# A change to a kernel

A Trainium2 kernel in raw Bass. Each change is traced through the code before it is run; then its result is given, and at the end why.

## The inputs

From the reference program:

~~~python
kernel_name = 'mk_gps_d1_gnn_r8_0c1124'
~~~

The reference program's inputs, by name, type and shape:

~~~text
x: float32 [2500, 512]
src: int32 [80000]
dst: int32 [80000]
L0_gnn_W_e: float32 [8, 512, 64]
L0_gnn_W_r: float32 [8, 512, 64]
L0_gnn_a: float32 [8, 320]
L0_mix_W_in: float32 [512, 512]
L0_mix_b_in: float32 [512]
L0_mix_Wq: float32 [64, 32]
L0_mix_Wk: float32 [64, 32]
L0_mix_Wv: float32 [64, 64]
L0_mix_W_out: float32 [512, 512]
L0_mix_b_out: float32 [512]
L0_ffn_gate_w: float32 [8, 512]
L0_ffn_w1: float32 [8, 256, 512]
L0_ffn_w2: float32 [8, 512, 256]
L0_ffn_w3: float32 [8, 256, 512]
L0_ffn_sw1: float32 [256, 512]
L0_ffn_sw2: float32 [512, 256]
~~~

## The kernel

This version passes the check below. Parts that the changes do not touch are left out, as marked.

~~~python
import concourse.bass as bass
from concourse import mybir
from contextlib import ExitStack
F32 = mybir.dt.float32
BF16 = mybir.dt.bfloat16
I32 = mybir.dt.int32
ALU = mybir.AluOpType
ACT = mybir.ActivationFunctionType
AX = mybir.AxisListType
N, E, F, HEADS, D = 2500, 80000, 512, 8, 64
SLICE, EXPERTS, INNER = 32, 8, 256
P = 128
L = 125
NB = N // L
KF = F // P
GROUP = 2
GE = GROUP * P
CHUNKS = P // HEADS
STRIP = P // KF
MAX_GROUPS = (E + NB * (GE - 1)) // GE
PIECE_GROUPS = -(-MAX_GROUPS // CHUNKS)
GROUPS = PIECE_GROUPS * CHUNKS
ST = GROUPS * GROUP
EP = ST * P
PIECE = EP // CHUNKS
PT = PIECE // P
ROW_BITS = P.bit_length() - 1
# ... lines 28 to 42 left out
EW = F + HEADS
BIG = 1e38
SMALLEST = 1e-15
def linker(eng, sem, base=0):
    count = [0]
    def link(ins):
        count[0] += 1
        ins.then_inc(sem, 1)
        eng.wait_ge(sem, base + count[0])
    link.count = count
    return link
def DS(start, size):
    return bass.ds(start, size)
def at_least(eng, sem, value):
    if value > 0:
        eng.wait_ge(sem, value)
def in_turns(turns, steps, bufs):
    groups = turns * bufs
    for n in range(groups + max(behind for behind, _ in steps)):
        for behind, step in steps:
            if behind <= n < groups + behind:
                step(n - behind, (n - behind) % bufs, (n - behind) // bufs)
def make_constants(nc, sb):
    c = {
        "row": sb("iota_row", [P, P], F32), "col": sb("iota_col", [P, 1], F32),
# ... lines 68 to 73 left out
def clear_semaphores(nc, sems):
    with nc.Block() as block:
        @block.gpsimd
        def _(pool):
            first, last = sems[0].num, sems[-1].num
            assert [one.num for one in sems] == list(range(first, last + 1))
            pool.sem_clear(range(first, last + 1))
def sort_and_project(nc, a, const, edge, vectors, group_block, merged, x_sb, space, tab_v, tab_e, tab_parts, parts, parts_in, local_ids):
    ident, ones, eps, row, rowb, identb, tri, col = (const[k] for k in ("ident", "ones", "eps", "row", "rowb", "identb", "tri", "col"))
    with ExitStack() as ctx:
        def sb(name, shape, dt=F32):
            return ctx.enter_context(nc.sbuf_tensor(name, shape, dt))
        def ps(name, shape):
            return ctx.enter_context(nc.psum_tensor(name, shape, F32))
        sems = []
        def sem(name):
            sems.append(ctx.enter_context(nc.semaphore(name)))
            return sems[-1]
        taken = [0]
        def of_space(size, dt=F32):
# ... lines 94 to 101 left out
        WIDE = ROW_SETS * P
# ... lines 103 to 117 left out
        row_parts = [of_space(PARTS * EW // 2)[0:L, :].bitcast(BF16).rearrange("p (s c) -> p s c", s=PARTS) for h in range(2)]
# ... lines 119 to 121 left out
        block_row = late[:, 5 * WIDE // 2:5 * WIDE // 2 + GROUPS]
# ... lines 123 to 126 left out
        qt_all, kt_all = sb("qt_all", [P, 2, N]), sb("kt_all", [P, 2, N])
        flat_q, flat_k = (one[:, :, :].rearrange("p g n -> p (g n)") for one in (qt_all, kt_all))
        w_in_t = flat_q[:, 0:KF * F].rearrange("p (c f) -> p c f", c=KF)
        w_in = flat_k[:, 0:KF * F].rearrange("p (k f) -> p k f", k=KF)
        product = [one[:, KF * F:2 * KF * F].rearrange("p (h k d) -> p h k d", k=KF, h=HEADS) for one in (flat_q, flat_k)]
        wqk2, wv2 = sb("wqk2", [P, 4 * SLICE]), sb("wv2", [P, 2 * D])
        b_in_col, b_out_row = sb("b_in_col", [P, KF]), sb("b_out_row", [1, F])
        bq_row, bk_col, bv_col = sb("bq_row", [1, HEADS * SLICE]), sb("bk_col", [P, 2]), sb("bv_col", [P, KF])
        w_node, term = sb("w_node", [P, KF, 2 * HEADS]), sb("term", [P, 3, KF, HEADS])
# ... lines 136 to 142 stand in the diff
        q_raw, q_exp = [sb(f"q_raw{h}", [L, HEADS * SLICE]) for h in range(2)], sb("q_exp", [L, HEADS, SLICE])
        q_max, q_sum, q_inv = sb("q_max", [L, HEADS]), sb("q_sum", [L, HEADS]), sb("q_inv", [L, HEADS])
        q_soft = [sb(f"q_soft{h}", [L, HEADS * SLICE]) for h in range(2)]
# ... lines 146 to 152 stand in the diff
        of_even, of_odd = sb("of_even", [P, P]), sb("of_odd", [P, P])
        limit = sb("limit", [P, NB])
        below, below_sum = sb("below", [P, 2, NB, ROW_SETS]), sb("below_sum", [P, 2, NB])
        head_count, tail_count = sb("head_count", [P, NB]), sb("tail_count", [P, NB + 1])
# ... lines 157 to 164 left out
        corner, head_weight = vectors["corner"], vectors["head_weight"]
        vectors_in = sem("vectors_in")
        ps_plain, ps_mirror = ps("ps_plain", [P, 1024]), ps("ps_mirror", [P, 512])
        ps_hr, ps_he, ps_xt, ps_qk, ps_sq = (ps(f"ps_{n}", [P, F]) for n in ("hr", "he", "xt", "qk", "sq"))
# ... lines 169 to 174 stand in the diff
        product_set, term_set, weights_set, var_set, dev_set = (sem(n) for n in ("product_set", "term_set", "weights_set", "var_set", "dev_set"))
        rows_sorted, rows_reversed, lanes_turned, mirror_kept = (sem(n) for n in ("rows_sorted", "rows_reversed", "lanes_turned", "mirror_kept"))
        lanes_sorted, rows_turned, upper_kept = (sem(n) for n in ("lanes_sorted", "rows_turned", "upper_kept"))
        below_set, below_counted, spread_set, spread_done = (sem(n) for n in ("below_set", "below_counted", "spread_set", "spread_done"))
        pick_set, keys_picked, map_done, merged_out = (sem(n) for n in ("pick_set", "keys_picked", "map_done", "merged_out"))
        xn_set, xt_done, xt_kept, hr_done, hr_kept, he_done, he_kept = (sem(n) for n in ("xn_set", "xt_done", "xt_kept", "hr_done", "hr_kept", "he_done", "he_kept"))
# ... lines 181 to 189 left out
        block = block_ctx.enter_context(nc.Block())
        MERGES = SORT_BITS - ROW_BITS
        AHEAD = 3
        TILES_A_PART = NB // X_PARTS
# ... lines 194 to 201 left out
        def _(sp):
# ... lines 203 to 205 left out
            for i in range(X_PARTS):
                at = slice(i * TILES_A_PART, (i + 1) * TILES_A_PART)
                sp.dma_start(x_sb[:, at, :], x_rows[:, at, :]).then_inc(x_in[i], 16)
# ... lines 209 to 215 left out
            for t in range(NB):
                sp.wait_ge(he_kept, t + 1)
                sp.dma_start(tab_e[cols(t), :], row_e[0:L, t % 2, :]).then_inc(rows_out[t % 2], 16)
                sp.wait_ge(u_set, t + 1)
                sp.dma_start(tab_v[cols(t), :], row_v[t % 2][0:L, :]).then_inc(rows_out[t % 2], 16)
# ... lines 221 to 236 left out
        def _(pool):
            g_ = nc.gpsimd
            g_.memset(wqk2[:, :], 0.0)
            g_.memset(wv2[:, :], 0.0).then_inc(zeroed, 1)
            g_.iota(row[:, :], pattern=[[1, P]], base=0, channel_multiplier=0, allow_small_or_imprecise_dtypes=True).then_inc(iotas_ready, 1)
            g_.iota(col[:, :], pattern=[[1, 1]], base=0, channel_multiplier=1, allow_small_or_imprecise_dtypes=True).then_inc(iotas_ready, 1)
            g_.memset(ones[:, :], 1.0).then_inc(consts_ready, 1)
            g_.memset(eps[:, :], 1e-5)
            g_.iota(parity_i[:, :], pattern=[[1, 1]], base=0, channel_multiplier=1).then_inc(iotas_ready, 1)
            g_.iota(row_iota[:, :], pattern=[[P, ROW_SETS]], base=0, channel_multiplier=1, allow_small_or_imprecise_dtypes=True).then_inc(iotas_ready, 1)
            g_.iota(v_iota[:, :], pattern=[[V_ROWS, V_SETS]], base=0, channel_multiplier=1, allow_small_or_imprecise_dtypes=True).then_inc(iotas_ready, 1)
            g_.iota(head_row_i[:, :], pattern=[[1, 1]], base=0, channel_multiplier=1).then_inc(iotas_ready, 1)
            g_.iota(head_col[:, :, :], pattern=[[-2, 2], [1, P // SLICE], [0, SLICE]], base=0, channel_multiplier=0,
# ... lines 250 to 255 stand in the diff
            g_.tensor_scalar(half_prd, a_row[:, :, 4, :], 0.5, None, ALU.mult).then_inc(square_link, 1)
            pool.wait_ge(fold_kept, 2)
            pool.wait_ge(w_e_in, 16)
            g_.tensor_tensor(product[0], w_e, a_part(0), ALU.mult).then_inc(product_set, 1)
            g_.tensor_tensor(product[1], w_e, a_part(1), ALU.mult).then_inc(product_set, 1)
            pool.wait_ge(w_r_in, 16)
            pool.wait_ge(term_set, 1)
            g_.tensor_tensor(product[0], w_r, a_part(2), ALU.mult).then_inc(product_set, 1)
            pool.wait_ge(square_link, 1)
            def in_place_order(one):
                return one.rearrange("p (h c r) -> p h c r", h=HEADS, c=KF)
            def square(t):
                h_r = row_v[t % 2][0:L, 0:F].rearrange("p (c h r) -> p h c r", c=KF, h=HEADS)
# ... lines 269 to 271 left out
                g_.tensor_tensor(in_place_order(squares[0:L, t % 2, :]), h_r, h_r, ALU.mult).then_inc(square_link, 1)
                pool.wait_ge(square_link, t + 2)
                flat = squares[0:L, t % 2, :].rearrange("p (h d) -> p h d", h=HEADS)
                g_.tensor_tensor(flat, flat, half_prd[0:L, :, :], ALU.mult).then_inc(squares_set, 1)
            def subtract(t, part):
                if part == 0:
# ... lines 278 to 280 left out
                    g_.tensor_tensor(rest[0:L, t % 2, :], row_v[t % 2][0:L, 0:F], row_parts[t % 2][:, 0, 0:F], ALU.subtract).then_inc(rest1_set, 1)
                else:
                    pool.wait_ge(part1_set, t + 1)
                    g_.tensor_tensor(rest[0:L, t % 2, :], rest[0:L, t % 2, :], row_parts[t % 2][:, 1, 0:F], ALU.subtract).then_inc(rest2_set, 1)
# ... lines 285 to 291 left out
        def _(dve):
# ... lines 293 to 300 left out
            rows = [late[:, h * WIDE:(h + 1) * WIDE] for h in range(2)]
# ... lines 302 to 418 left out
                v.scalar_tensor_tensor(edge["local"][:, :].rearrange("p (v j) -> p v j", j=GROUP), block_row[:, :].unsqueeze(2).broadcast_to([P, GROUPS, GROUP]),
                                       -float(L), source.rearrange("p (v j) -> p v j", j=GROUP), ALU.mult, ALU.add).then_inc(map_done, 1)
# ... lines 421 to 541 left out
        def _(pe):
# ... lines 543 to 556 left out
            for c in range(KF):
                half = c % 2 * D
# ... lines 559 to 567 left out
            def turn_lanes(m):
                at, sets = m % 2 * ROW_BITS % 2, sets_of(m)
# ... lines 570 to 732 left out
        def _(act):
# ... lines 734 to 736 left out
            for h in range(2):
                act.dma_start(wqk2[h * D:(h + 1) * D, h * SLICE:(h + 1) * SLICE], a["L0_mix_Wq"]).then_inc(mix_in, 16)
                act.dma_start(wqk2[h * D:(h + 1) * D, (2 + h) * SLICE:(3 + h) * SLICE], a["L0_mix_Wk"]).then_inc(mix_in, 16)
                act.dma_start(wv2[h * D:(h + 1) * D, h * D:(h + 1) * D], a["L0_mix_Wv"]).then_inc(mix_in, 16)
            act.dma_start(b_in_col[:, :], a["L0_mix_b_in"].rearrange("(k p) -> p k", p=P), allow_slow_non_contiguous=True).then_inc(mix_in, 16)
            act.dma_start(a_row, a["L0_gnn_a"].rearrange("h (c d) -> h c d", d=D).partition_broadcast(P)).then_inc(a_in, 16)
# ... lines 743 to 746 left out
            for c in range(KF):
                act.wait_ge(w_in_turned, c + 1)
                sc.copy(w_in_t[:, c, :], banks[c][:, :]).then_inc(w_in_kept, 1)
# ... lines 750 to 754 left out
            sc.copy(bv_col[:, :], ps_sq[:, 260:264]).then_inc(fold_kept, 1)
# ... lines 756 to 759 left out
            def reverse_rows(m):
                sets, at = sets_of(m), m % 2 * ROW_BITS % 2
                first = ROW_SETS - 1 if last_merge(m) else 0
                act.wait_ge(rows_sorted, m + 1)
                sc.copy(backward[:, first:sets, :], by_row[at][:, first:sets, ::-1]).then_inc(rows_reversed, 1)
            def keep_mirror(m):
# ... lines 766 to 770 left out
                else:
                    half = sets_of(m) * P // 2
                    ins = sc.copy(mirror[:, 0:half], ps_mirror[:, 0:half])
                ins.then_inc(mirror_kept, 1)
            def keep_upper(m):
                sets = sets_of(m)
                act.wait_ge(rows_turned, m + 1)
                sc.copy(upper[:, 0:sets, :], ps_back[:, 0:sets * P].rearrange("p (a x) -> p a x", x=P)[:, :, P // 2:P]).then_inc(upper_kept, 1)
            def keep_x(t):
# ... lines 780 to 782 left out
                sc.copy(xn_t[t % 2][:, :, :], ps_xt[:, 0:KF * L].rearrange("p (k n) -> p k n", k=KF)).then_inc(xt_kept, 1)
            def keep_q(t):
                act.wait_ge(qt_done, t + 1)
                sc.copy(qt_all[:, :, cols(t)], ps_sq[:, 256:256 + 2 * L].rearrange("p (g n) -> p g n", g=2)).then_inc(qt_kept, 1)
# ... lines 787 to 789 left out
            def part(t, n):
# ... lines 791 to 793 left out
                sc.copy(row_parts[t % 2][:, n, 0:F], source_row).then_inc(kept, 1)
# ... lines 795 to 801 left out
            sc.activation(deviation[:, :], moments[:, :, 1], ACT.Sqrt, bias=eps[0:L, 0:1]).then_inc(dev_set, 1)
            keep_x(0)
            for t in range(NB):
# ... lines 805 to 808 left out
                sc.copy(row_v[t % 2][0:L, 0:F].rearrange("p (c h r) -> p h c r", c=KF, h=HEADS),
# ... lines 810 to 812 left out
                    keep_q(t - 2)
                if t < MAP and n % 2 == 0:
                    reverse_rows(n // 2)
                if t >= 1:
# ... lines 817 to 823 stand in the diff
                    keep_upper(n // 2)
                if t >= 1:
                    part(t - 1, 2)
                act.wait_ge(s_done, t + 1)
                if t >= 2:
                    act.wait_ge(u_set, t - 1)
                sc.copy(row_s[t % 2][:, :], ps_sq[0:L, 0:2 * HEADS]).then_inc(s_kept, 1)
# ... lines 831 to 833 left out
                sc.copy(q_raw[t % 2][:, :], ps_qk[0:L, 0:256])
                for g in range(2):
                    ins = sc.activation(kt_all[:, g, cols(t)], ps_qk[:, 256 + g * L:256 + (g + 1) * L], ACT.Identity, bias=bk_col[:, g:g + 1])
# ... lines 837 to 845 left out
            size = N // X_PARTS
# ... lines 847 to 850 left out
            for t in range(NB):
# ... lines 852 to 856 left out
                sc.copy(k_rows[t % 2][:, :], (ps_xt, ps_qk)[t % 2][0:L, 0:2 * P]).then_inc(k_kept, 1)
            for g in range(2):
                act.wait_ge(kxn_turned, g + 1)
                sc.copy(kxn_t[:, g, :, :].rearrange("p k n -> p (k n)"), ps_plain[:, g * F:(g + 1) * F]).then_inc(kxn_kept, 1)
# ... lines 861 to 864 left out
            sc.copy(kvw[:, 1, :], ps_he[:, :]).then_inc(kvw_kept, 1)
        block_ctx.close()
        clear_semaphores(nc, sems)
def score_edges(nc, a, const, edge, vectors, group_block, tab_v, parts, parts_in, scores, merged, keys, keys_in, local_ids):
    ident, row, col = const["ident"], const["row"], const["col"]
    BUFS, RING, TURN = 3, 6, 12
    ID_GROUPS, ID_SETS = 4, 3
    PAIRS, MARKS, SET = 4, 2, P // (GROUP * HEADS)
    assert GROUPS % SET == 0 and SET % 2 == 0
    TURNS = GROUPS // TURN
    assert TURNS * TURN == GROUPS and GROUP == 2 and ID_GROUPS * ID_SETS == TURN
    HALF = EW // 2
    with ExitStack() as ctx:
        def sb(name, shape, dt=F32):
            return ctx.enter_context(nc.sbuf_tensor(name, shape, dt))
        def ps(name, shape, dt=F32):
            return ctx.enter_context(nc.psum_tensor(name, shape, dt))
        def sem(name):
            return ctx.enter_context(nc.semaphore(name))
        def sbs(name, shape, dt=F32):
            return [sb(f"{name}{h}", shape, dt) for h in range(BUFS)]
        rows = [sb(f"rows_v{q}", [P, GROUP, EW]) for q in range(RING)]
# ... lines 887 to 899 left out
        z_set, summed = sem("z_set"), sem("summed")
# ... lines 901 to 903 left out
        gathered = [sem(f"gathered{h}") for h in range(RING)]
        score_out = [sem(f"score_out{h}") for h in range(BUFS)]
# ... lines 906 to 915 left out
        def _(sp):
            for h in range(HEADS):
                rows_of_head = slice(h * CHUNKS, (h + 1) * CHUNKS)
                sp.dma_start(keys[rows_of_head, 1:PIECE + 1], merged[1:1 + EP, :].rearrange("(c x) o -> c (x o)", c=CHUNKS)).then_inc(keys_in, 16)
                sp.dma_start(keys[rows_of_head, 0:1], merged[0:EP, :].rearrange("(c x) o -> c (x o)", c=CHUNKS)[:, 0:1],
                             allow_slow_non_contiguous=True).then_inc(keys_in, 16)
                sp.dma_start(keys[rows_of_head, PIECE + 1:PIECE + 2], merged[2:2 + EP, :].rearrange("(c x) o -> c (x o)", c=CHUNKS)[:, PIECE - 1:PIECE],
                             allow_slow_non_contiguous=True).then_inc(keys_in, 16)
            for n in range(GROUPS // 2):
                u = use_of(n)
                sp.wait_ge(score_kept, u + 1)
                for c in range(KF):
                    sp.dma_start(scores[c * HEADS:(c + 1) * HEADS, n * 2 * GE:(n + 1) * 2 * GE],
                                 score[u % BUFS][c * STRIP:c * STRIP + HEADS, :]).then_inc(score_out[u % BUFS], 16)
# ... lines 930 to 936 left out
            for u in range(USES, USES + BUFS):
                sp.wait_ge(score_out[u % BUFS], 16 * stores_before(u))
        @block.gpsimd
        def _(pool):
            for n in range(GROUPS):
                q = n % RING
                if n >= RING:
                    pool.wait_ge(collected, n - RING + 1)
                for j in range(GROUP):
                    tile = n * GROUP + j
                    nc.gpsimd.indirect_dma_start(rows[q][:, j, :], None, tab_v,
                                                 bass.IndirectOffsetOnAxis(ap=edge["dst"][:, tile:tile + 1], axis=0)).then_inc(gathered[q], 16)
        @block.vector
        def _(dve):
            v = nc.vector
            def locate(n, q, turn):
                if n % 2 == 0:
# ... lines 954 to 956 left out
                    v.tensor_scalar(onehot_t[n // 2 % MARKS][:, :, :, :].rearrange("p i j e -> p (i j e)"), ids[q // ID_GROUPS][:, x:x + 2 * GE], col[0:L, 0:1], None, ALU.is_equal).then_inc(located, 1)
            def differ(n, q, turn, j):
# ... lines 959 to 961 left out
                v.tensor_tensor(w[q % RING][:, j, :].rearrange("p (a b) -> p a b", a=2), rows[q % RING][:, j, :].rearrange("p (a b) -> p a b", a=2),
                                ps_u[j][:, :, 0:HALF], ALU.subtract).then_inc(differed, 1)
# ... lines 964 to 976 left out
        def _(pe):
# ... lines 978 to 999 left out
            def add_heads(n, q, turn):
                if n % 2 == 1:
# ... lines 1002 to 1008 left out
                    ins.then_inc(summed, 1)
                if n % SET == SET - 1:
# ... lines 1011 to 1014 left out
                    nc.tensor.transpose(ps_heads[u % 2][:, 0:P], terms[k % 2][:, :, :].rearrange("p h t -> p (h t)"), ident[:, :]).then_inc(summed, 1)
            in_turns(TURNS, ((2, expand_first), (2, expand_second), (7, add_heads), (3, transpose)), TURN)
        @block.scalar
        def _(act):
            sc = nc.scalar
            def fetch_ids(n, q, turn):
                if q % ID_GROUPS == 0:
                    at_least(act, located, (n - TURN + ID_GROUPS) // 2)
                    act.dma_start(ids[q // ID_GROUPS][:, :], local_ids[DS(n, ID_GROUPS), :].rearrange("g x -> (g x)").partition_broadcast(L)).then_inc(ids_in[q // ID_GROUPS], 16)
            def magnitudes(n, q, turn):
                h = n // 2 % PAIRS
                at_least(act, turned, n + 1)
                if n // 2 >= PAIRS:
                    act.wait_ge(summed, use_of(n // 2 - PAIRS) + 1)
                sc.activation(w_abs[h][:, :, n % 2, :], ps_w[:, :, :], ACT.Abs).then_inc(abs_set, 1)
            def collect(n, q, turn):
                if n >= 2 * SET:
                    act.wait_ge(summed, use_of_terms(n // SET - 2) + 1)
                t = n % SET * GROUP
                sc.copy(terms[n // SET % 2][:, :, t:t + GROUP].rearrange("p h t -> p t h"), w[q % RING][:, :, F:EW]).then_inc(collected, 1)
            def keep_use(u, width):
                act.wait_ge(summed, u + 1)
                at_least(act, score_out[u % BUFS], 16 * stores_before(u))
                sc.copy(score[u % BUFS][:, 0:width], ps_heads[u % 2][:, 0:width]).then_inc(score_kept, 1)
            def keep_scores(n, q, turn):
                if n % 2 == 1:
                    keep_use(use_of(n // 2), 2 * GE)
# ... lines 1042 to 1048 stand in the diff
        def sem(name):
            return ctx.enter_context(nc.semaphore(name))
        reset = sb("reset", [P, PIECE + 1])
        alpha, from_right, in_last = sb("alpha", [P, PIECE]), sb("from_right", [P, PIECE]), sb("in_last", [P, PIECE], BF16)
        in_first = keys[:, 0:PIECE].bitcast(F32)
        lowest = sb("lowest", [P, 1])
        score_parts = (alpha[:, :], from_right[:, :], from_left, weights.rearrange("p c i h -> p (c i h)"))
        ends = sb("ends", [P, 4])
        pieces = sb("pieces", [HEADS, CHUNKS, 4])
        state = sb("state", [HEADS, CHUNKS, 2])
        carries, carry_p = sb("carries", [HEADS, CHUNKS, 2]), sb("carry_p", [P, 2])
        BATCH = 4
        batches = [(i, min(BATCH, PT - i)) for i in range(0, PT, BATCH)]
        STRETCH = 4 * BATCH
        stretches = [(i * P, min(i + STRETCH, PT) * P) for i in range(0, PT, STRETCH)]
        ps_t = [ctx.enter_context(nc.psum_tensor(f"ps_weight_t{h}", [P, BATCH, P], F32)) for h in range(2)]
        scores_in = [sem(f"scores_in{k}") for k in range(KF + 1)]
        first_added = sem("first_part_added")
        link_s, ends_set, ends_out, pieces_in = sem("softmax_link"), sem("ends_set"), sem("ends_out"), sem("pieces_in")
# ... lines 1068 to 1072 left out
        def _(sp):
            for k, part in enumerate(score_parts):
                sp.dma_start(part, scores[k * HEADS:(k + 1) * HEADS, :].rearrange("h (c x) -> (h c) x", c=CHUNKS)).then_inc(scores_in[k], 16)
            sp.wait_ge(first_added, 1)
            sp.dma_start(score_parts[1], scores[KF * HEADS:(KF + 1) * HEADS, :].rearrange("h (c x) -> (h c) x", c=CHUNKS)).then_inc(scores_in[KF], 16)
            sp.wait_ge(ends_set, 1)
            sp.dma_start(carry[0:P, :], ends[:, :]).then_inc(ends_out, 16)
            sp.wait_ge(ends_out, 16)
            sp.dma_start(pieces[:, :, :], carry[0:P, :].rearrange("(h c) k -> h c k", c=CHUNKS)).then_inc(pieces_in, 16)
            sp.wait_ge(carries_set, 1)
            sp.dma_start(carry[P:2 * P, 0:2].rearrange("(h c) k -> h c k", c=CHUNKS), carries[:, :, :]).then_inc(carries_out, 16)
            sp.wait_ge(carries_out, 16)
            sp.dma_start(carry_p[:, :], carry[P:2 * P, 0:2]).then_inc(carry_in, 16)
        @block.vector
        def _(dve):
            v = nc.vector
            link = linker(dve, link_s)
            dve.wait_ge(keys_in, 16 * 3 * HEADS)
# ... lines 1091 to 1097 left out
            v.tensor_copy(ends[:, 2:3], in_first[:, PIECE - 1:PIECE])
# ... lines 1099 to 1108 left out
            v.tensor_tensor_scan(from_left[:, :], reset[:, 0:PIECE], alpha[:, :], -BIG, ALU.add, ALU.max)
            link(v.tensor_tensor_scan(from_right[:, ::-1], reset[:, 1:PIECE + 1][:, ::-1], alpha[:, ::-1], -BIG, ALU.add, ALU.max))
            v.tensor_copy(ends[:, 0:1], from_left[:, PIECE - 1:PIECE])
            link(v.tensor_copy(ends[:, 1:2], from_right[:, 0:1]))
            dve.sem_inc(ends_set, 1)
            link(v.tensor_tensor(from_right[:, :], from_left[:, :], from_right[:, :], ALU.max))
            dve.wait_ge(pieces_in, 16)
            v.tensor_tensor_scan(state[:, :, 0], pieces[:, :, 2], pieces[:, :, 0], -BIG, ALU.add, ALU.max)
            v.tensor_tensor_scan(state[:, ::-1, 1], pieces[:, ::-1, 3], pieces[:, ::-1, 1], -BIG, ALU.add, ALU.max)
# ... lines 1118 to 1124 stand in the diff
                link(v.scalar_tensor_tensor(from_right[:, at], in_first[:, at], carry_p[:, 0:1], from_right[:, at], ALU.add, ALU.max))
                link(v.scalar_tensor_tensor(from_right[:, at], in_last[:, at], carry_p[:, 1:2], from_right[:, at], ALU.add, ALU.max))
                v.tensor_tensor(alpha[:, at], alpha[:, at], from_right[:, at], ALU.subtract).then_inc(shifted, 1)
            v.memset(sums[:, :, :], 0.0)
        @block.scalar
        def _(act):
            for n, (begin, end) in enumerate(stretches):
                act.wait_ge(shifted, n + 1)
                nc.scalar.activation(alpha[:, begin:end], alpha[:, begin:end], ACT.Exp).then_inc(exped, 1)
                for b, (i, size) in enumerate(batches):
                    if begin <= i * P < end:
                        act.wait_ge(turned[b % 2], b // 2 + 1)
                        for x in range(size):
                            ins = nc.scalar.copy(weights[:, :, i + x, :], ps_t[b % 2][:, x, :].rearrange("p (h c) -> p c h", h=HEADS))
                        ins.then_inc(kept[b % 2], 1)
        @block.tensor
        def _(pe):
            for b, (i, size) in enumerate(batches):
                pe.wait_ge(exped, i // STRETCH + 1)
                if b >= 2:
                    pe.wait_ge(kept[b % 2], b // 2)
# ... lines 1146 to 1174 stand in the diff
        def _(pool):
            for n in range(GROUPS):
                q = n % RING
                if n >= RING:
                    pool.wait_ge(messages_set, n - RING + 1)
                for j in range(GROUP):
                    tile = n * GROUP + j
                    nc.gpsimd.indirect_dma_start(rows[q][:, j, :], None, tab_e,
                                                 bass.IndirectOffsetOnAxis(ap=edge["dst"][:, tile:tile + 1], axis=0)).then_inc(gathered[q], 16)
# ... lines 1184 to 1236 stand in the diff
    NC = NB // CHUNK
    STAGED = 4
    HG = EXPERTS + INNER
    LOW = 14
    LISTED_AT = 1
    HALF_BITS = 6
    assert NC * CHUNK == NB
    with ExitStack() as ctx:
        def sb(name, shape, dt=F32):
            return ctx.enter_context(nc.sbuf_tensor(name, shape, dt))
        def ps(name, shape):
            return ctx.enter_context(nc.psum_tensor(name, shape, F32))
        def sem(name):
            return ctx.enter_context(nc.semaphore(name))
        rest = raw_space[:, 0:STAGED * F]
        staged = [rest[0:L, h * F:(h + 1) * F] for h in range(STAGED)]
        in_place = rest[0:L, 0:NB * P // 2].bitcast(BF16).rearrange("p (t x) -> p t x", t=NB)
        in_tile = idle[0][0:L, 0:NB * TOKEN_TILES].rearrange("p (t c) -> p t c", t=NB)
        halves_in_tile = idle[1][0:L, 0:NB * TOKEN_TILES].bitcast(BF16).rearrange("p (t i c) -> p t i c", t=NB, i=2)
# ... lines 1256 to 1259 left out
        inverse = sb("inverse", [L, NB * HEADS])
# ... lines 1261 to 1292 left out
        def _(sp):
            sp.dma_start(ffn["gate_up"][:, :, :], a["gate_up"]).then_inc(s["gate_up_in"], 16)
            sp.dma_start(ffn["shared_down"][:, :, :], a["shared_down"]).then_inc(s["shared_in"], 16)
            for k in range(KF):
                sp.dma_start(ffn["up"][:, k, :, :], a["up"][:, k, :, :]).then_inc(experts_in, 16)
            sp.wait_ge(s["sums_used"], NC)
            for e in range(0, EXPERTS, EXPERTS // 2):
                sp.dma_start(ffn["down"][:, e:e + EXPERTS // 2, :, :], a["down"][:, e:e + EXPERTS // 2, :, :]).then_inc(experts_in, 16)
            sp.wait_ge(s["shared_in"], 16)
        @block.gpsimd
        def _(pool):
# ... lines 1304 to 1306 left out
            for n in range(NB):
                pool.wait_ge(s["staged_set"], n + 1)
                nc.gpsimd.dma_start(tab_x[n * L:(n + 1) * L, :], staged[n % STAGED]).then_inc(xn2_out[n % STAGED], 16)
            for t in range(NB):
                pool.wait_ge(s["y_added"], t + 1)
                nc.gpsimd.dma_start(tab_r[t * L:(t + 1) * L, :], x_sb[:, t, :]).then_inc(residual_out, 16)
            for q in range(STAGED):
                pool.wait_ge(xn2_out[q], 16 * (NB // STAGED))
        @block.vector
# ... lines 1316 to 1333 stand in the diff
                link(ins)
                for t in tiles(c):
                    ins = v.bn_aggr(moments[:, t, :], stats[:, t, :])
                ins.then_inc(s["var"], 1)
            def normalize(c):
                dve.wait_ge(s["dev"], c + 1)
                link(v.reciprocal(rstd[:, c * CHUNK:(c + 1) * CHUNK], deviation[:, c * CHUNK:(c + 1) * CHUNK]))
                for t in tiles(c):
# ... lines 1342 to 1344 left out
                    v.tensor_scalar(staged[t % STAGED], x_sb[:, t, :], moments[:, t, 0:1], rstd[:, t:t + 1], ALU.subtract, ALU.mult).then_inc(s["staged_set"], 1)
            share_out(0)
            add_up(0)
# ... lines 1348 to 1410 left out
            for t in range(NB):
                dve.wait_ge(s["y_done"], t + 1)
                v.tensor_tensor(x_sb[:, t, :], ps_y[t % 2][0:L, :], x_sb[:, t, :], ALU.add).then_inc(s["y_added"], 1)
# ... lines 1414 to 1473 left out
        def _(act):
            sc = nc.scalar
            def deviate(c):
                act.wait_ge(s["var"], c + 1)
                at = slice(c * CHUNK, (c + 1) * CHUNK)
# ... lines 1479 to 1489 left out
            def gelu(t):
                act.wait_ge(s["hg_kept"], t + 1)
                one = hid(t)[:, EXPERTS:HG]
# ... lines 1493 to 1514 left out
def run_experts(nc, const, ffn, tokens, tab_x, tab_r, residual_out, experts_in, out):
    ident = const["ident"]
    LAST = TOKEN_TILES - 1
    with ExitStack() as ctx:
        def sb(name, shape, dt=F32):
            return ctx.enter_context(nc.sbuf_tensor(name, shape, dt))
        def ps(name):
            return ctx.enter_context(nc.psum_tensor(name, [P, F], F32))
        def sem(name):
            return ctx.enter_context(nc.semaphore(name))
        rows, residual = sb("token_rows", [P, F]), sb("residual", [P, F])
# ... lines 1526 to 1532 left out
        def _(pool):
            for t in range(TOKEN_TILES + 3):
# ... lines 1535 to 1541 left out
                if 2 <= t <= TOKEN_TILES + 1:
                    nc.gpsimd.indirect_dma_start(residual[:, :], None, tab_r, bass.IndirectOffsetOnAxis(ap=tokens["id"][:, t - 2:t - 1], axis=0)).then_inc(s["residual_in"], 16)
                if t >= 3:
                    nc.gpsimd.indirect_dma_start(out, bass.IndirectOffsetOnAxis(ap=tokens["place"][:, t - 3:t - 2], axis=0), y[:, :], None,
                                                 bounds_check=N - 1, oob_is_err=False).then_inc(s["y_out"], 16)
            pool.wait_ge(s["y_out"], 16 * TOKEN_TILES)
        @block.vector
        def _(dve):
# ... lines 1550 to 1552 left out
            def activate(t):
                dve.wait_ge(s["tanh_set"], t + 1)
                v.scalar_tensor_tensor(gate[:, :], gate[:, :], 1.0, ps_up[:, 0:INNER], ALU.add, ALU.mult).then_inc(s["gated"], 1)
                dve.wait_ge(s["gated"], t + 1)
                dve.wait_ge(s["h_turned"], t + 1)
                v.scalar_tensor_tensor(hidden[:, :], ps_up[:, INNER:2 * INNER], 0.5, gate[:, :], ALU.mult, ALU.mult).then_inc(s["hidden_set"], 1)
# ... lines 1559 to 1572 left out
        def _(pe):
# ... lines 1574 to 1576 left out
            def turn(t):
                pe.wait_ge(s["gathered"], t * 16 + 16)
# ... lines 1579 to 1603 left out
            pe.wait_ge(experts_in, 16 * (KF + 2))
# ... lines 1605 to 1617 left out
        def _(act):
# ... lines 1619 to 1621 left out
            def keep_x(t):
                act.wait_ge(s["turned"], t + 2)
                act.wait_ge(s["up_done"], t + 1)
                sc.copy(x_t[:, :, :].rearrange("p k n -> p (k n)"), ps_t[:, :]).then_inc(s["kept"], 1)
            def tanh(t):
                act.wait_ge(s["up_done"], t + 2)
                act.wait_ge(s["hidden_set"], t + 1)
                sc.activation(gate[:, :], ps_up[:, 0:INNER], ACT.Tanh, scale=0.5).then_inc(s["tanh_set"], 1)
            def keep_hidden(t):
                act.wait_ge(s["h_turned"], t + 2)
                act.wait_ge(s["y_done"], t + 1)
                sc.copy(hidden_t[:, :, :].rearrange("p k n -> p (k n)"), ps_h[:, 0:INNER]).then_inc(s["h_kept"], 1)
# ... lines 1634 to 1641 left out
            tanh(LAST)
            keep_hidden(LAST)
def program(nc, a, out):
    def dram(name, shape, dt=F32):
# ... lines 1646 to 1652 stand in the diff
    with ExitStack() as ctx:
        def sb(name, shape, dt=F32):
            return ctx.enter_context(nc.sbuf_tensor(name, shape, dt))
        def sem(name):
            return ctx.enter_context(nc.semaphore(name))
        const = make_constants(nc, sb)
        edge = {"dst": sb("edge_dst", [P, ST], I32), "local": sb("edge_local", [P, ST])}
# ... lines 1660 to 1681 stand in the diff
        idle = [edge["local"][:, :], edge["dst"][:, :].bitcast(F32)]
# ... lines 1683 to 1689 stand in the diff
def lay_out(inputs, np):
    def turned(name):
        return np.moveaxis(inputs[name], -1, 0)
    def chunks(one):
        return one.reshape((-1, P) + one.shape[1:]).swapaxes(0, 1)
# ... lines 1695 to 1697 left out
    laid = {name: inputs[name] for name in _INS}
    laid.update(up=chunks(up), gate_up=chunks(gate_up), down=down, shared_down=chunks(turned('L0_ffn_sw2')))
    return laid
def kernel(**inputs):
# ... lines 1702 to 1707 left out
    for name, laid in lay_out(inputs, _np).items():
# ... lines 1709 to 1715 left out
~~~

## The check

Each version is built for the chip and then run in the instruction-level simulator with its race detector on. The run must end, and the outputs must be finite and agree with the reference within bounds. A version can fail by a data race, a semaphore race, a deadlock, NaN or inf, wrong values, a read of memory that it has not written, or a refusal by the build. The simulator fills memory that was never written with NaN and refuses most reads of bytes that still belong to an earlier tile.

## Change 1, to the kernel above

~~~diff
--- before.py
+++ after.py
@@ -136,7 +136,7 @@
         stats, moments = sb("stats", [L, NB, 6]), sb("moments", [L, NB, 2])
         deviation, rstd = sb("deviation", [L, NB]), sb("rstd", [L, NB])
         xn, xn_t = [sb(f"xn{h}", [L, F]) for h in range(2)], [sb(f"xn_t{h}", [P, KF, L]) for h in range(2)]
-        row_v, row_e = [sb(f"row_v{h}", [P, EW]) for h in range(2)], sb("row_e", [P, 2, F])
+        row_v, row_e = [sb(f"row_v{h}", [P, EW]) for h in range(2)], sb("row_e", [P, 2, EW])
         squares, rest = sb("squares", [P, 2, F]), sb("rest", [P, 2, F])
         row_s, square_sum = [sb(f"row_s{h}", [L, 2 * HEADS]) for h in range(2)], sb("square_sum", [L, HEADS])
         row_u, rest_u = sb("row_u", [L, HEADS]), sb("rest_u", [L, HEADS])
@@ -146,7 +146,7 @@
         k_tops, k_max, k_sum, k_inv = sb("k_tops", [P, 2, NB]), sb("k_max", [P, 2]), sb("k_sum", [P, 2]), sb("k_inv", [P, 2])
         head_row_i, head_row = sb("head_row_i", [P, 1], I32), sb("head_row", [P, 1])
         same_head, first_head = sb("same_head", [P, 2, P]), sb("first_head", [1, P])
-        k_rows, kxn, kvw = q_raw, squares, row_e
+        k_rows, kxn, kvw = q_raw, squares, row_e[:, :, 0:F]
         kxn_t = rest[:, :, :].rearrange("p g (k n) -> p g k n", k=KF)
         kv_t = row_v[0][:, 0:F].rearrange("p (g c n) -> p g c n", g=2, c=2)
         parity_i, parity = sb("parity_i", [P, 1], I32), sb("parity", [P, 1])
@@ -169,6 +169,7 @@
         ps_back = ps_plain
         iotas_ready, consts_ready, ends_set, edges_in, zeroed = (sem(n) for n in ("iotas_ready", "consts_ready", "ends_set", "edges_in", "zeroed"))
         w_in_in, mix_in, w_r_in, w_e_in, a_in, w_out_in = (sem(n) for n in ("w_in_in", "mix_in", "w_r_in", "w_e_in", "a_in", "w_out_in"))
+        row_ones_set = sem("row_ones_set")
         X_PARTS = 4
         x_in = [sem(f"x_in{i}") for i in range(X_PARTS)]
         v_link, w_in_turned, w_in_kept, folded, fold_kept = (sem(n) for n in ("sort_v_link", "w_in_turned", "w_in_kept", "folded", "fold_kept"))
@@ -250,6 +251,7 @@
                     allow_small_or_imprecise_dtypes=True).then_inc(iotas_ready, 1)
             g_.iota(head_i[:, :], pattern=[[1, 1]], base=0, channel_multiplier=1).then_inc(iotas_ready, 1)
             g_.memset(ends[:, :], PAD_RECORD).then_inc(ends_set, 1)
+            g_.memset(row_e[:, :, :], 1.0).then_inc(row_ones_set, 1)
             def a_part(i):
                 return a_row[:, :, i, :].unsqueeze(2).broadcast_to([P, HEADS, KF, D])
             pool.wait_ge(a_in, 16)
@@ -817,7 +819,9 @@
                     exp_q(t - 1)
                     part(t - 1, 1)
                 act.wait_ge(he_done, t + 1)
-                sc.copy(row_e[0:L, t % 2, :], ps_he[0:L, :]).then_inc(he_kept, 1)
+                if t == 0:
+                    act.wait_ge(row_ones_set, 1)
+                sc.copy(row_e[0:L, t % 2, :].rearrange("p (h x) -> p h x", h=HEADS)[:, :, 0:D], ps_he[0:L, :].rearrange("p (h d) -> p h d", h=HEADS)).then_inc(he_kept, 1)
                 if t < MAP and n % 2 == 0:
                     keep_mirror(n // 2)
                 elif t < MAP:
@@ -1042,7 +1046,7 @@
                 if n % SET == SET - 1:
                     keep_use(use_of_terms(n // SET), P)
             in_turns(TURNS, ((9, magnitudes), (9, collect), (0, fetch_ids), (13, keep_scores)), TURN)
-def softmax_weights(nc, const, scores, keys, keys_in, carry, weights, from_left, sums, denominators):
+def softmax_weights(nc, const, scores, keys, keys_in, carry, weights, from_left, sums):
     with ExitStack() as ctx:
         def sb(name, shape, dt=F32):
             return ctx.enter_context(nc.sbuf_tensor(name, shape, dt))
@@ -1118,7 +1122,6 @@
             link(v.memset(carries[:, :, :], -BIG))
             v.tensor_copy(carries[:, 1:CHUNKS, 0], state[:, 0:CHUNKS - 1, 0])
             v.tensor_copy(carries[:, 0:CHUNKS - 1, 1], state[:, 1:CHUNKS, 1]).then_inc(carries_set, 1)
-            v.memset(denominators[:, :, :], 0.0)
             dve.wait_ge(carry_in, 16)
             for begin, end in stretches:
                 at = slice(begin, end)
@@ -1146,29 +1149,27 @@
                 for x in range(size):
                     ins = nc.tensor.transpose(ps_t[b % 2][:, x, :], alpha[:, (i + x) * P:(i + x + 1) * P], const["ident"][:, :])
                 ins.then_inc(turned[b % 2], 1)
-def gather_messages(nc, const, edge, group_block, weights, tab_e, sums, denominators):
-    row = const["row"]
-    BUFS, RING, TURN = 3, 6, 12
+def gather_messages(nc, const, edge, group_block, weights, tab_e, sums):
+    row, ones = const["row"], const["ones"]
+    BUFS, SUMS, RING, TURN, MARKS = 3, 2, 6, 12, 4
     TURNS = GROUPS // TURN
-    assert TURNS * TURN == GROUPS and TURN == 2 * RING
+    HALF = EW // 2
+    assert TURNS * TURN == GROUPS and TURN == 2 * RING and TURN % MARKS == 0
     with ExitStack() as ctx:
         def sb(name, shape, dt=F32):
             return ctx.enter_context(nc.sbuf_tensor(name, shape, dt))
         def sem(name):
             return ctx.enter_context(nc.semaphore(name))
-        rows = [sb(f"rows_e{q}", [P, GROUP, F]) for q in range(RING)]
-        messages = [sb(f"messages{h}", [P, GROUP, F]) for h in range(BUFS)]
-        onehot = [sb(f"node_onehot{h}", [P, GROUP, L]) for h in range(BUFS)]
-        ps_sum = [ctx.enter_context(nc.psum_tensor(f"ps_sum{h}", [L, F], F32)) for h in range(BUFS)]
-        ps_den = [ctx.enter_context(nc.psum_tensor(f"ps_den{h}", [L, 512], F32)) for h in range(BUFS)]
+        rows = [sb(f"rows_e{q}", [P, GROUP, EW]) for q in range(RING)]
+        messages = [sb(f"messages{h}", [P, GROUP, EW]) for h in range(BUFS)]
+        onehot = [sb(f"node_onehot{h}", [P, GROUP, L]) for h in range(MARKS)]
+        ps_sum = [ctx.enter_context(nc.psum_tensor(f"ps_sum{h}", [L, 2, 512], F32)) for h in range(SUMS)]
         PAIR = GROUP * HEADS
-        ps_beside = [ctx.enter_context(nc.psum_tensor(f"ps_beside{h}", [P, 512], F32)) for h in range(2)]
-        laid = [one[:, 0:RING * PAIR] for one in ps_beside]
-        node_row = [one[:, RING * PAIR:RING * PAIR + L] for one in ps_beside]
-        rows_laid, weights_laid = sem("node_rows_laid"), sem("weights_laid")
+        ps_beside = ctx.enter_context(nc.psum_tensor("ps_beside", [P, 512], F32))
+        laid = [ps_beside[:, h * RING * PAIR:(h + 1) * RING * PAIR] for h in range(2)]
+        weights_laid, distance_set, onehot_set = sem("weights_laid"), sem("distance_set"), sem("onehot_set")
         messages_set, summed, added = (sem(n) for n in ("messages_set", "e_summed", "e_added"))
         gathered = [sem(f"e_gathered{q}") for q in range(RING)]
-        link_s = sem("gather_link")
         tile_weights = weights.rearrange("p c i h -> p (c i) h")
         block = ctx.enter_context(nc.Block())
         @block.gpsimd
@@ -1184,53 +1185,54 @@
         @block.vector
         def _(dve):
             v = nc.vector
-            link = linker(dve, link_s)
-            for h in range(2):
-                ins = v.tensor_copy(node_row[h], row[:, 0:L])
-            ins.then_inc(rows_laid, 1)
-            dve.wait_ge(rows_laid, 1)
             def weigh(n, q, turn):
                 h = q % BUFS
+                if q % RING == 0:
+                    at_least(dve, weights_laid, n // RING + 1)
                 at_least(dve, summed, n - BUFS + 1)
-                at_least(dve, weights_laid, turn * 2 + (q // RING + 1))
-                v.tensor_tensor(onehot[h][:, :, :], node_row[q // RING].unsqueeze(1).broadcast_to([P, GROUP, L]),
-                                edge["local"][:, DS(n * GROUP, GROUP)].unsqueeze(2).broadcast_to([P, GROUP, L]), ALU.is_equal)
-                at_least(dve, gathered[q % RING], turn * (32 * GROUP) + (q // RING + 1) * 16 * GROUP)
+                at_least(dve, gathered[q % RING], 16 * GROUP * (n // RING + 1))
                 of_group = laid[q // RING][:, q % RING * PAIR:(q % RING + 1) * PAIR]
-                v.tensor_tensor(messages[h][:, :, :].rearrange("p j (h d) -> p (j h) d", d=D),
-                                rows[q % RING][:, :, :].rearrange("p j (h d) -> p (j h) d", d=D),
-                                of_group.unsqueeze(2).broadcast_to([P, PAIR, D]), ALU.mult).then_inc(messages_set, 1)
+                v.tensor_tensor(messages[h][:, :, :].rearrange("p j (h x) -> p (j h) x", h=HEADS),
+                                rows[q % RING][:, :, :].rearrange("p j (h x) -> p (j h) x", h=HEADS),
+                                of_group.unsqueeze(2).broadcast_to([P, PAIR, D + 1]), ALU.mult).then_inc(messages_set, 1)
             def add_up(n, q, turn):
                 b = dve.value_load(group_block[0:1, DS(n, 1)], min_val=0, max_val=NB - 1)
                 at_least(dve, summed, n + 1)
                 at_least(dve, added, n)
-                total = sums[:, DS(b, 1), :].rearrange("p o f -> p (o f)")
-                v.tensor_tensor(total, ps_sum[q % BUFS][:, :], total, ALU.add)
-                den = denominators[:, DS(b, 1), :].rearrange("p o h -> p (o h)")
-                v.tensor_tensor(den, ps_den[q % BUFS][:, 0:HEADS], den, ALU.add).then_inc(added, 1)
-            in_turns(TURNS, ((0, weigh), (2, add_up)), TURN)
+                total = sums[:, DS(b, 1), :].rearrange("p o (i x) -> p (o i) x", i=2)
+                v.tensor_tensor(total, ps_sum[q % SUMS][:, :, 0:HALF], total, ALU.add).then_inc(added, 1)
+            in_turns(TURNS, ((0, weigh), (1, add_up)), TURN)
         @block.tensor
         def _(pe):
             def add_edges(n, q, turn):
-                h = q % BUFS
+                at_least(pe, onehot_set, n + 1)
                 at_least(pe, messages_set, n + 1)
-                at_least(pe, added, n - BUFS + 1)
+                at_least(pe, added, n - SUMS + 1)
                 for j in range(GROUP):
-                    nc.tensor.matmul(ps_sum[h][:, :], onehot[h][:, j, :], messages[h][:, j, :], start=j == 0, stop=j == GROUP - 1)
-                    ins = nc.tensor.matmul(ps_den[h][:, 0:HEADS], onehot[h][:, j, :],
-                                           tile_weights[:, DS(n * GROUP + j, 1), :].rearrange("p o h -> p (o h)"),
-                                           start=j == 0, stop=j == GROUP - 1)
+                    for half in range(2):
+                        ins = nc.tensor.matmul(ps_sum[q % SUMS][:, half, 0:HALF], onehot[q % MARKS][:, j, :], messages[q % BUFS][:, j, half * HALF:(half + 1) * HALF],
+                                               start=j == 0, stop=j == GROUP - 1)
                 ins.then_inc(summed, 1)
             in_turns(TURNS, ((0, add_edges),), TURN)
         @block.scalar
         def _(act):
-            act.wait_ge(rows_laid, 1)
+            sc = nc.scalar
             def lay_weights(n, q, turn):
                 if q % RING == 0:
                     at_least(act, messages_set, n - RING)
-                    nc.scalar.copy(laid[q // RING], tile_weights[:, DS(n * GROUP, RING * GROUP), :].rearrange("p j h -> p (j h)")).then_inc(weights_laid, 1)
-            in_turns(TURNS, ((0, lay_weights),), TURN)
-def route_and_share(nc, a, const, ffn, x_sb, sums, denominators, spare, raw_space, idle, tokens, tab_x, tab_r, residual_out, experts_in):
+                    sc.copy(laid[q // RING], tile_weights[:, DS(n * GROUP, RING * GROUP), :].rearrange("p j h -> p (j h)")).then_inc(weights_laid, 1)
+            def distances(n, q, turn):
+                at_least(act, summed, n - MARKS + 1)
+                for j in range(GROUP):
+                    tile = n * GROUP + j
+                    ins = sc.activation(onehot[q % MARKS][:, j, :], row[:, 0:L], ACT.Abs, bias=edge["local"][:, tile:tile + 1], scale=-1.0)
+                ins.then_inc(distance_set, 1)
+            def marks(n, q, turn):
+                at_least(act, distance_set, n + 1)
+                one = onehot[q % MARKS][:, :, :].rearrange("p j l -> p (j l)")
+                sc.activation(one, one, ACT.Relu, bias=ones[:, 0:1], scale=-1.0).then_inc(onehot_set, 1)
+            in_turns(TURNS, ((0, lay_weights), (0, distances), (1, marks)), TURN)
+def route_and_share(nc, a, const, ffn, x_sb, sums, spare, raw_space, idle, tokens, tab_x, tab_r, residual_out, experts_in):
     ident, tri, ones, row, eps = (const[k] for k in ("ident", "tri", "ones", "row", "eps"))
     IH = INNER // P
     CHUNK = 4
@@ -1316,18 +1318,19 @@
         def _(dve):
             v = nc.vector
             link = linker(dve, s["link"])
-            den = denominators[:, :, :].rearrange("p b h -> p (b h)")
-            link(v.tensor_scalar(inverse[:, :], den, 1e-16, None, ALU.add))
+            by_heads = sums[:, :, :].rearrange("p b (h x) -> p (b h) x", h=HEADS)
+            link(v.tensor_scalar(inverse[:, :], by_heads[:, :, D], 1e-16, None, ALU.add))
             link(v.reciprocal(inverse[:, :], inverse[:, :]))
             def tiles(c):
                 return range(c * CHUNK, (c + 1) * CHUNK)
             def share_out(c):
-                at, heads = slice(c * CHUNK, (c + 1) * CHUNK), slice(c * CHUNK * HEADS, (c + 1) * CHUNK * HEADS)
-                by_head = sums[:, at, :].rearrange("p b (h d) -> p (b h) d", d=D)
+                heads = slice(c * CHUNK * HEADS, (c + 1) * CHUNK * HEADS)
+                by_head = by_heads[:, heads, 0:D]
                 link(v.tensor_tensor(by_head, by_head, inverse[:, heads].unsqueeze(2).broadcast_to([L, CHUNK * HEADS, D]), ALU.mult))
             def add_up(c):
                 at = slice(c * CHUNK, (c + 1) * CHUNK)
-                link(v.tensor_tensor(x_sb[:, at, :], x_sb[:, at, :], sums[:, at, :], ALU.add))
+                one = x_sb[:, at, :].rearrange("p b (h d) -> p (b h) d", d=D)
+                link(v.tensor_tensor(one, one, by_heads[:, c * CHUNK * HEADS:(c + 1) * CHUNK * HEADS, 0:D], ALU.add))
                 dve.sem_inc(s["sums_used"], 1)
                 for t in tiles(c):
                     ins = v.bn_stats(stats[:, t, :], x_sb[:, t, :])
@@ -1646,7 +1649,7 @@
         return nc.dram_tensor(name, shape, dt, kind="Internal").ap()
     merged = dram("sorted_records", [EP + 2, 1], I32)
     local_ids = dram("local_ids", [GROUPS, GE], BF16)
-    tab_v, tab_e = dram("target_rows", [N, EW]), dram("message_rows", [N, F])
+    tab_v, tab_e = dram("target_rows", [N, EW]), dram("message_rows", [N, EW])
     tab_parts = dram("source_parts", [N, PARTS * EW], BF16)
     tab_x, tab_r = dram("token_rows_in", [N, F]), dram("residual_rows", [N, F])
     scores, carry = dram("scores", [(KF + 1) * HEADS, EP]), dram("carry", [2 * P, 4])
@@ -1660,22 +1663,22 @@
         group_block = sb("group_block", [1, GROUPS], I32)
         x_sb = sb("x_sb", [L, NB, F])
         assert NB * PARTS * EW <= 2 * (NB * F + CHUNKS * PT * HEADS)
-        edge_space, denominators = sb("edge_space", [P, NB * F + CHUNKS * PT * HEADS]), sb("denominators", [L, NB, HEADS])
+        edge_space = sb("edge_space", [P, NB * EW + CHUNKS * PT * HEADS])
         parts = edge_space[0:L, 0:NB * PARTS * EW // 2].bitcast(BF16).rearrange("p (b s c) -> p b s c", b=NB, s=PARTS)
         parts_in = sem("parts_in")
         marks = ExitStack()
         vectors = {"corner": marks.enter_context(nc.sbuf_tensor("corner", [P, KF], F32)),
                    "head_weight": marks.enter_context(nc.sbuf_tensor("head_weight", [P, KF, STRIP], F32))}
         sort_and_project(nc, a, const, edge, vectors, group_block, merged, x_sb, edge_space[:, :], tab_v, tab_e, tab_parts, parts, parts_in, local_ids)
-        sums_space = edge_space[:, 0:NB * F]
-        weights_space = edge_space[:, NB * F:NB * F + CHUNKS * PT * HEADS]
+        sums_space = edge_space[:, 0:NB * EW]
+        weights_space = edge_space[:, NB * EW:NB * EW + CHUNKS * PT * HEADS]
         weights = weights_space.rearrange("p (c i h) -> p c i h", c=CHUNKS, h=HEADS)
         sums = sums_space[0:L, :].rearrange("p (b f) -> p b f", b=NB)
         keys_in = sem("keys_in")
         with nc.sbuf_tensor("keys", [P, PIECE + 2], I32) as keys:
             score_edges(nc, a, const, edge, vectors, group_block, tab_v, parts, parts_in, scores, merged, keys, keys_in, local_ids)
-            softmax_weights(nc, const, scores, keys, keys_in, carry, weights, sums_space[:, 0:PIECE], sums, denominators)
-        gather_messages(nc, const, edge, group_block, weights, tab_e, sums, denominators)
+            softmax_weights(nc, const, scores, keys, keys_in, carry, weights, sums_space[:, 0:PIECE], sums)
+        gather_messages(nc, const, edge, group_block, weights, tab_e, sums)
         marks.close()
         ffn = {"up": sb("up_t", [P, KF, EXPERTS, 2 * INNER]), "down": sums_space[:, 0:EXPERTS * INNER // P * F].rearrange("p (e i f) -> p e i f", e=EXPERTS, f=F),
                "gate_up": sb("gate_up_t", [P, KF, EXPERTS + INNER]), "shared_down": sb("shared_down_t", [P, INNER // P, F])}
@@ -1683,7 +1686,7 @@
         tokens = {"expert": sb("token_expert", [1, TOKEN_TILES], I32), "id": sb("token_id", [P, TOKEN_TILES], I32),
                   "place": sb("token_place", [P, TOKEN_TILES], I32)}
         residual_out, experts_in = sem("residual_out"), sem("experts_in")
-        route_and_share(nc, a, const, ffn, x_sb, sums, denominators, sums_space[:, EXPERTS * INNER // P * F:NB * F], weights_space, idle, tokens, tab_x, tab_r, residual_out, experts_in)
+        route_and_share(nc, a, const, ffn, x_sb, sums, sums_space[:, EXPERTS * INNER // P * F:NB * EW], weights_space, idle, tokens, tab_x, tab_r, residual_out, experts_in)
         run_experts(nc, const, ffn, tokens, tab_x, tab_r, residual_out, experts_in, out)
 _INS = ['x', 'src', 'dst', 'L0_gnn_W_e', 'L0_gnn_W_r', 'L0_gnn_a', 'L0_mix_W_in', 'L0_mix_b_in', 'L0_mix_Wq',
         'L0_mix_Wk', 'L0_mix_Wv', 'L0_mix_W_out', 'L0_mix_b_out']
~~~

### Trace

1. Hunks in order.
- `row_e` grows from [P, 2, 512] to [P, 2, 520], and `kvw` becomes its first 512 columns.
- New semaphore `row_ones_set`. Pool fills `row_e` with 1.0, and ACT waits at t == 0 and writes 64 of every 65 columns.
- `softmax_weights` loses `denominators` and its memset.
- `gather_messages`: rows, messages and sums are 520 wide. `onehot` has 4 slots, filled by ACT. `ps_sum` is 2 × 2 banks. `ps_beside` is one bank with both halves of `laid`. `ps_den`, `node_row`, `rows_laid` and the link are gone.
- `route_and_share` reads the denominator from column D of each head.
- `tab_e` is [N, EW], `edge_space` holds NB*EW, and `spare` ends at NB*EW.

2. Sizes. MAX_GROUPS = 85100 // 256 = 332, PIECE_GROUPS = 21, GROUPS = 336, PIECE = 5376, PT = 42. The weights take 16*42*8 = 5376 columns from 10400 on. `from_left` is columns 0 to 5376 of the sums space, so the two are disjoint. `edge_space` gains 160 floats (640 bytes) and `denominators` gives back 20*8*4 = 640 bytes. `row_e` adds 64 bytes. The gather phase adds 384 + 192 + 1000 bytes, but `keys` is already released there. Growth is small and the total cannot be formed from the printed lines.

3. Are the ones in `row_e` ordered? Pool's `g_.memset(row_e[:, :, :], 1.0).then_inc(row_ones_set, 1)` covers both slots before Pool's first printed wait, `pool.wait_ge(a_in, 16)`. ACT waits for 1 before its first copy. SP waits `he_kept, t + 1` before the store, so the memset reaches the DMA through ACT. Slot 1 is covered by the same wait, since ACT writes it later in its own stream. Columns 64, 129, ... , 519 keep 1.0 because the copy writes `[:, :, 0:D]` of a 65-wide head. The wait for the store of t-2 stands in left-out lines and concerns the same slot. The later `kvw[:, 1, :]` copy writes 512 columns; other uses of `kvw` are left out.

4. The multiply. `rows` viewed as "p (j h) x" has h step 65 and j step 520 = 8*65, so the dims merge. `of_group` is [P, 16] broadcast to 65. There is one PSUM input and one SBUF input, which VectorE allows. Column 64 of a head becomes weight × 1.0, the denominator term.

5. Matmuls. Each half writes 260 fp32 columns into its own bank of `ps_sum[q % 2]`, with start at j == 0. The zero region of the first matmul is that one bank, so half 1 cannot clear half 0. Bits stay set for j == 1, which accumulates. `total` viewed as [L, 2, 260] matches `ps_sum[...][:, :, 0:HALF]`.

6. Slot reuse for `ps_sum` and `messages`. PE at n waits `added` ≥ n-1, the reader of group n-2 in the same banks. At n = 2 that is 1, and at n = 335 it is 334. DVE `weigh(n)` waits `summed` ≥ n-2, so matmul n-3 is done with slot n % 3. `add_up(n)` waits `added` ≥ n, which orders its read of `sums` after the previous write.

7. `onehot`. `distances(n)` waits `summed` ≥ n-3, which is matmul n-4 finished, and n % 4 is the same slot. TURN = 12 is divisible by 4. `marks(n)` waits `distance_set` ≥ n+1 and works in place, so the same-engine read-after-write has a semaphore. PE waits `onehot_set` ≥ n+1. Values: |local − row| is an integer, and relu(1 − d) is 1 for d = 0 and 0 otherwise, large padding ids included. `ones[:, 0:1]` needs 128 partitions; its declaration is left out.

8. Can the loops lock? ACT's step n+1 runs `distances(n+1)` before `marks(n)` and needs `summed` ≥ n-2. PE's matmul n needs `marks(n)`, `weigh(n)` and `add_up(n-2)`. DVE runs `weigh(n)` before `add_up(n-1)`, and of `summed`, `weigh(n)` needs only ≥ n-2. At n = 6 `weigh(6)` needs `weights_laid` ≥ 2 from `lay_weights(6)`, which follows `distances(5)` (`summed` ≥ 2) and `marks(4)`. No cycle appears.

9. `laid` data. `lay_weights(12)` waits `messages_set` ≥ 6, so `weigh(0..5)` have finished with `laid[0]`. `weigh(12)` waits `weights_laid` ≥ 3. The bytes themselves are ordered.

10. `laid` by bank. RING * PAIR = 6*16 = 96. `laid[0]` is columns 0 to 96 and `laid[1]` columns 96 to 192 of the one `ps_beside`, so 768 bytes of a single 2 KiB bank, all four quadrants. Before the change they stood in two tensors of one bank each. Does anything keep ACT's write of one half from DVE's reads of the other? `lay_weights(6)` waits `at_least(act, messages_set, n - RING)`, which is 0 and emits no wait. ACT's earlier waits in its queue reach only `summed` ≥ 2 by `distances(5)`. That proves messages 0 and 1 done, nothing about 2 to 5. So DVE's `weigh(2)` to `weigh(5)`, reading `laid[0]` in that bank, are unordered with ACT's copy into `laid[1]`.

11. Does a later order rescue it? At n = 12, `lay_weights(12)` waits for `messages_set` ≥ 6, and ACT has passed `distances(11)` with `summed` ≥ 8, so messages 0 to 7 are done. `weigh(8)` to `weigh(11)` still read `laid[1]` while ACT writes `laid[0]`. At n = 330, `distances(329)` gives `summed` ≥ 326, leaving `weigh(326)` to `weigh(329)` open. The conflict returns every six groups. The PSUM page of the Trainium skill says that two engines on one bank and quadrant at once raise `PSUM_COLLISION` even at disjoint columns, ACT against DVE included. `weigh` waits for gathers while ACT does not, so ACT normally runs ahead and the overlap is plausible.

12. Routing. `by_heads` is [L, 160, 65] and `by_heads[:, :, D]` is [L, 160], the shape of `inverse`. `share_out(c)` multiplies 32 heads × 64 columns and leaves column 64 alone. `add_up` views x_sb as [L, 32, 64], matching. The `down` load waits `sums_used` ≥ NC, so tile 15, which now straddles column 8192, is finished first. Users of `spare` are in left-out lines.

13. Weighing. Layouts, counts and slot reuse hold. The fault met is step 10: merging the two `ps_beside` banks removed the separation that let ACT lay weights ahead while DVE multiplies, and no semaphore replaces it. The forecast is a PSUM bank conflict between `sc.copy(laid[1], ...)` and the `weigh` multiplies, reported as a data race. The remaining doubt is whether the detector counts disjoint columns of one bank.

Verdict before the run: it fails with a data race (chance of passing: 24 in 100).

### Result

The version failed with a data race.

~~~text
PsumBankConflict: PSUM bank conflict (core 0): Activation WRITE(ps_beside) and the earlier DVE READ(ps_beside) both use PSUM bank 4, partitions 0-31, and nothing orders them: the earlier instruction is DVE instruction #2325 and engine Activation is only synchronized with DVE instructions through #2323.
Prior Instruction I-40741 : DVE TensorTensor wait:S[e_gathered2]>=32 out=[dt.float32@messages2_set:[[1040, 128], [1, 1040]]] in=[dt.float32@rows_e2_set:[[1040, 128], [1, 1040]], dt.float32@ps_beside_set+32:[[512, 128], [1, 16], [0, 65]]] op=AluOpType.mult  update:S[messages_set]++1
Current Instruction I-50205 : ACT TensorCopy out=[dt.float32@ps_beside_set+96:[[512, 128], [1, 96]]] in=[dt.float32@edge_space_set+10496:[[15776, 128], [1, 96]]]  update:S[weights_laid]++1
~~~

## Trying a fix

Step 10 found this fault. Bank 4 is `ps_beside`. The READ at column offset 32 with `e_gathered2` >= 32 is `weigh(2)` on `laid[0]`; the WRITE at offset 96, from edge_space column 10496 = 10400 + 96, is `lay_weights(6)` on `laid[1]`. DVE #2325 is beyond the covered #2323. The halves need separate banks.

~~~diff
--- before.py
+++ after.py
@@ -1166,6 +1166,6 @@
         ps_sum = [ctx.enter_context(nc.psum_tensor(f"ps_sum{h}", [L, 2, 512], F32)) for h in range(SUMS)]
         PAIR = GROUP * HEADS
-        ps_beside = ctx.enter_context(nc.psum_tensor("ps_beside", [P, 512], F32))
-        laid = [ps_beside[:, h * RING * PAIR:(h + 1) * RING * PAIR] for h in range(2)]
+        ps_beside = [ctx.enter_context(nc.psum_tensor(f"ps_beside{h}", [P, 512], F32)) for h in range(2)]
+        laid = [one[:, 0:RING * PAIR] for one in ps_beside]
         weights_laid, distance_set, onehot_set = sem("weights_laid"), sem("distance_set"), sem("onehot_set")
         messages_set, summed, added = (sem(n) for n in ("messages_set", "e_summed", "e_added"))
~~~

Each half gets its own 2 KiB bank. `lay_weights(n)` waits for `messages_set` >= n - 6, which covers the last reader of the same half, group n - 7, so the bank is free. PSUM holds 4 + 2 = 6 of 8 banks, and no semaphore or SBUF byte is added. What remains is a fault the stop hid: later in the gather loop, or among the users of `spare` in left-out lines, which now starts inside tile 15. Chance of passing: 82 in 100.

The patched version passed the check.

The run confirms, in the simulator and not on a chip, that giving each half its own bank removes the fault, and that the users of `spare` raise none. It cures the fault: the existing wait again covers every earlier access to the written bank. The change's packing into one bank is given up. By the printed waits, one bank could also stay if `lay_weights` waited for `messages_set` ≥ n; ACT could then no longer lay weights ahead of the multiplies (not run).

## Why change 1 failed

The deciding rule is that PSUM accesses of two engines must be ordered by bank × quadrant, not by address. It comes from the message and the Trainium skill's PSUM page. Before the change a bank for each half protected these lines, so a wait sized for reuse of one half's bytes was enough. By that page a chip would be harmed when the two overlap in time: `PSUM_COLLISION`, and mostly wrong data for the colliding reader (not run).

The trace in hindsight. The forecast before the run was right, and step 10 decided it.

Step 11's argument that ACT runs ahead is loose: through `summed` ACT inherits the gathers of groups four or more behind its own, so its lead is bounded. The missing order does not rest on it.

The result settles step 13's doubt: disjoint columns of one bank do conflict. Steps 2, 3, 7 and 12 left space, `kvw`, `ones` and `spare` to unprinted lines. Reaching simulation settles the space, and the patched version keeps the other parts unchanged and passes, so for the simulator they hold.

To carry over. When PSUM buffers that two engines fill and read in turn are packed into one bank, recheck each wait against every access by the other engine to that bank and quadrant, since a wait sized for reuse of the same columns may no longer suffice.
